# A change to a kernel

A Trainium2 kernel in Tile for eight cores. Each change is traced through the code before it is run; then its result is given, and at the end why.

## The inputs

From the reference program:

~~~python
kernel_name = 'mk_seq_preln_d1_jaxref_r8_81d390'
~~~

The reference program's inputs, by name, type and shape, before any split over the cores:

~~~text
L0_attn_x: bfloat16 [16, 256, 128]
L0_attn_Wq: bfloat16 [128, 128]
L0_attn_Wk: bfloat16 [128, 128]
L0_attn_Wv: bfloat16 [128, 128]
L0_attn_Wo: bfloat16 [128, 128]
L0_ffn_Wg: bfloat16 [128, 8]
L0_ffn_W1: bfloat16 [8, 128, 512]
L0_ffn_b1: bfloat16 [8, 512]
L0_ffn_W2: bfloat16 [8, 512, 128]
L0_ffn_b2: bfloat16 [8, 128]
L0_ffn_Ws1: bfloat16 [128, 512]
L0_ffn_bs1: bfloat16 [512]
L0_ffn_Ws2: bfloat16 [512, 128]
L0_ffn_bs2: bfloat16 [128]
~~~

## The kernel

This version passes the check below.

~~~python
import ml_dtypes
import numpy as np
from concourse import bass, mybir
F32 = mybir.dt.float32
BF = mybir.dt.bfloat16
AF = mybir.ActivationFunctionType
ALU = mybir.AluOpType
AX = mybir.AxisListType
ALL = ("core_a", "core_b", "hbm")
def input_shard_spec():
    return {"L0_attn_x": (ALL, None, None)}
def _consts():
    o = np.arange(128)
    same = (o[:, None] // 8) == (o[None, :] // 8)
    ident = np.eye(128)
    cen = ident - same / 8.0
    keep = o[None, :] % 8 != 7
    last = (o[:, None] % 8 == 7) & same
    cqm = cen * keep
    ckm = (ident - last) * keep
    bs = same & (o[None, :] % 8 == 7)
    tri = o[:, None] <= o[None, :]
    iota = np.broadcast_to(np.repeat(np.arange(1, 65), 8), (128, 512))
    hm = np.stack([o // 8 == i for i in range(16)], axis=1)
    ca = np.concatenate([cqm, cen, ckm, ident, bs], axis=1).astype(ml_dtypes.bfloat16)
    cb = np.concatenate([tri, iota], axis=1).astype(ml_dtypes.bfloat16)
    return ca, cb, hm.astype(np.float32)
def kernel(tc, ins, outs):
    with tc.manual_schedule():
        _body(tc, ins, outs)
def _body(tc, ins, outs):
    nc = tc.nc
    x = ins["L0_attn_x"]
    out = outs[0]
    ca_np, cb_np, hm_np = _consts()
    ca_d = nc.inline_tensor(ca_np, name="ca_d")
    cb_d = nc.inline_tensor(cb_np, name="cb_d")
    hm_d = nc.inline_tensor(hm_np, name="hm_d")
    pe, act, dve, pool = nc.tensor, nc.scalar, nc.vector, nc.gpsimd
    with tc.sbuf_pool(name="cst", bufs=1) as cst, tc.sbuf_pool(name="wk", bufs=2) as wk, tc.psum_pool(
        name="ps", bufs=1
    ) as ps:
        x_sb = cst.tile([128, 4, 128], BF, name="x_sb")
        xr = x.rearrange("b (p j) e -> p b j e", j=2)
        wraw = cst.tile([128, 4, 128], BF, name="wraw")
        ca = cst.tile([128, 640], BF, name="ca")
        cb = cst.tile([128, 640], BF, name="cb")
        hm = cst.tile([128, 16], F32, name="hm")
        w1 = cst.tile([128, 9, 512], BF, name="w1")
        wl = cst.tile([9, 512], BF, name="wl")
        nwl = nc.dram_tensor("nwl", [9, 512], BF)
        w2 = cst.tile([128, 8, 4, 128], BF, name="w2")
        ws2 = cst.tile([128, 4, 128], BF, name="ws2")
        wg = cst.tile([128, 8], BF, name="wg")
        wgl = cst.tile([128, 8], BF, name="wgl")
        b2c = cst.tile([9, 128], BF, name="b2c")
        half = cst.tile([128, 2], F32, name="half")
        ebase = cst.tile([128, 16], F32, name="ebase")
        wz = cst.tile([128, 512], BF, name="wz")
        neg1 = cst.tile([128, 2], F32, name="neg1")
        junk = cst.tile([128, 1], F32, name="junk")
        def rows(ap):
            return ap.partition_broadcast(128)
        W1, Ws1, Wg = ins["L0_ffn_W1"], ins["L0_ffn_Ws1"], ins["L0_ffn_Wg"]
        nc.sync.dma_start(out=x_sb[:, 0:2, :], in_=xr[:, 0])
        act.dma_start(out=wraw[:, 0, :], in_=ins["L0_attn_Wq"][:, :])
        nc.sync.dma_start(out=ca[:], in_=ca_d[:])
        act.dma_start(out=wraw[:, 1, :], in_=ins["L0_attn_Wk"][:, :])
        nc.sync.dma_start(out=hm[:], in_=hm_d[:])
        act.dma_start(out=wraw[:, 2, :], in_=ins["L0_attn_Wv"][:, :])
        nc.sync.dma_start(out=x_sb[:, 2:4, :], in_=xr[:, 1])
        act.dma_start(out=wraw[:, 3, :], in_=ins["L0_attn_Wo"][:, :])
        nc.sync.dma_start(out=cb[:], in_=cb_d[:])
        nc.sync.dma_start(out=wg[:], in_=Wg[:, :])
        nc.sync.dma_start(out=wgl[:], in_=rows(Wg[127, :]))
        nc.sync.dma_start(out=wl[0:8, :], in_=W1[:, 127, :])
        nc.sync.dma_start(out=wl[8:9, :], in_=Ws1[127:128, :])
        nc.sync.dma_start(out=ws2[:], in_=ins["L0_ffn_Ws2"].rearrange("(f c) h -> f c h", c=4))
        nc.sync.dma_start(out=b2c[0:8, :], in_=ins["L0_ffn_b2"][:, :])
        nc.sync.dma_start(out=b2c[8:9, :], in_=ins["L0_ffn_bs2"].rearrange("(c h) -> c h", c=1))
        nc.sync.dma_start(out=w1[127:128, 0:8, :], in_=ins["L0_ffn_b1"].rearrange("(c e) f -> c e f", c=1))
        nc.sync.dma_start(out=w1[127:128, 8, :], in_=ins["L0_ffn_bs1"].rearrange("(c f) -> c f", c=1))
        nc.sync.dma_start(out=w1[0:127, 8, :], in_=Ws1[0:127, :])
        def load_w1(lo, n):
            nc.sync.dma_start(out=w1[0:127, lo : lo + n, :], in_=W1[lo : lo + n, 0:127, :].rearrange("e h f -> h e f"))
        def load_w1l(lo, n):
            pool.dma_start(
                out=w1[0:127, lo : lo + n, :], in_=nwl[lo : lo + n, :].partition_broadcast(127), accum_op=ALU.add, max_dma_last_dim=4096
            )
        def load_w2(lo, n):
            nc.sync.dma_start(
                out=w2[:, lo : lo + n], in_=ins["L0_ffn_W2"][lo : lo + n].rearrange("e (f c) h -> f e c h", c=4)
            )
        cen, ident, bsm = ca[:, 128:256], ca[:, 384:512], ca[:, 512:640]
        tri, iota = cb[:, 0:128], cb[:, 128:640].rearrange("p (c e) -> p c e", e=8)
        def pm(shape, dt=F32):
            return ps.tile(shape, dt, name="pm", tag="pm", bufs=2)
        def sc_tile(shape, name):
            return ps.tile(shape, F32, name=name, tag="sc", bufs=2)
        dve.memset(wz[:], 0.0)
        pool.memset(half[:], -0.5)
        pool.memset(neg1[:], -1.0)
        va = [cst.tile([128, 2, 16, 9], BF, name=f"va{b}") for b in range(2)]
        xl2 = [cst.tile([128, 2, 128], BF, name=f"xl2_{b}") for b in range(2)]
        cwb = [cst.tile([128, 2, 9], BF, name=f"cwb{b}") for b in range(2)]
        for b in range(2):
            pool.memset(va[b][:, :, :, 8:9], 1.0)
            pool.memset(xl2[b][:, :, 127:128], 1.0)
            pool.memset(cwb[b][:, :, 8:9], 0.1)
        pool.memset(ebase[:], float(np.e))
        def warm(dst, n, cols=512):
            for _ in range(n):
                pe.matmul(dst[:, 0:cols], wz[:, 0:128], wz[:, 0:cols], start=True, stop=True)
        warmup = sc_tile([128, 1024], "warmup")
        warm(warmup, 8)
        wqk = cst.tile([128, 4, 128], BF, name="wqk")
        wvo = cst.tile([128, 2, 128], BF, name="wvo")
        wqd, wqc, wkc, wkd = (wqk[:, i, :] for i in range(4))
        wvt, wot = wvo[:, 0, :], wvo[:, 1, :]
        def ln_stats(srcs, rs, mv):
            st = wk.tile([128, 2, 6], F32, name="st")
            for j in range(2):
                dve.bn_stats(st[:, j, :], srcs[j])
            for j in range(2):
                dve.bn_aggr(mv[:, j, :], st[:, j, :])
            dve.tensor_scalar_add(rs[:], mv[:, :, 1], 1e-5)
            pool.tensor_tensor(rs[:], rs[:], half[:], op=ALU.pow)
        def ln_apply(dst, src, rs, mv, j):
            dve.tensor_scalar(dst, src, mv[:, j, 0:1], rs[:, j : j + 1], op0=ALU.subtract, op1=ALU.mult)
        QA = {}
        KM = [cst.tile([128, 16, 256], BF, name=f"km{b}") for b in range(2)]
        dve.memset(KM[0][:, 10:16, :], 0.0)
        QKV = {}
        def qkv(b):
            rs = wk.tile([128, 2], F32, name="rs")
            mv = wk.tile([128, 2, 2], F32, name="mv")
            ln_stats([x_sb[:, 2 * b + j, :] for j in range(2)], rs, mv)
            if b == 0:
                dve.memset(KM[1][:, 8:10, :], 0.0)
                pw = pm([128, 4, 128])
                pe.matmul(pw[:, 0:2, :].rearrange("p a b -> p (a b)"), wraw[:, 0, :], ca[:, 0:256], start=True, stop=True)
                pe.matmul(pw[:, 2:4, :].rearrange("p a b -> p (a b)"), wraw[:, 1, :], ca[:, 128:384], start=True, stop=True)
                act.copy(wqk[:], pw[:])
            yield
            xln = wk.tile([128, 2, 128], BF, name="xln")
            pt = pm([128, 256], BF)
            for j in range(2):
                ln_apply(xln[:, j, :], x_sb[:, 2 * b + j, :], rs, mv, j)
                pe.transpose(pt[:, j * 128 : (j + 1) * 128], xln[:, j, :], ident)
            xt = wk.tile([128, 256], BF, name="xt")
            dve.tensor_copy(xt[:], pt[:])
            if b == 0:
                pw2 = pm([128, 2, 128])
                for i in range(2):
                    pe.matmul(pw2[:, i, :], wraw[:, 2 + i, :], ident, start=True, stop=True)
                act.copy(wvo[:], pw2[:])
            yield
            pc = pm([128, 2, 256])
            for i, w in enumerate((wqc, wkc)):
                pe.matmul(pc[:, i, :], w, xt[:], start=True, stop=True)
            if b == 0:
                warm(warmup, 2)
            yield
            if b == 0:
                pa = [pm([128, 256]), ps.tile([128, 256], F32, name="pab", tag="py")]
            else:
                pat = pm([128, 2, 256])
                pa = [pat[:, i, :] for i in range(2)]
            sq = wk.tile([128, 2, 256], BF, name="sq")
            for i in (1, 0):
                act.activation(sq[:, i, :], pc[:, i, :], AF.Square, scale=float(1 / np.sqrt(7.0)))
            for i, w in ((1, wkd), (0, wqd)):
                pe.matmul(pa[i][:], w, xt[:], start=True, stop=False)
                pe.matmul(pa[i][:], bsm, sq[:, i, :], start=False, stop=True)
            if b == 0:
                warm(warmup, 3)
            qa = wk.tile([128, 256], BF, name="qa")
            km = KM[b]
            ka = wk.tile([128, 256], BF, name="ka")
            QA[b] = qa
            def mask(h):
                dve.tensor_scalar_mul(km[:, h, :], ka[:], hm[:, h : h + 1])
            if b == 0:
                act.copy(ka[:], pa[1][:])
            else:
                dve.tensor_copy(ka[:], pa[1][:])
            dve.tensor_copy(qa[:], pa[0][:])
            nd = 10 if b == 0 else 8
            if b == 0:
                for h in range(6):
                    mask(h)
            for h in range(nd, 16):
                nc.sync.dma_start(out=km[8 * h : 8 * h + 8, h, :], in_=ka[8 * h : 8 * h + 8, :])
            if b == 0:
                load_w1(0, 4)
                load_w1(4, 4)
                load_w1l(8, 1)
                load_w1l(0, 4)
                load_w1l(4, 4)
            else:
                load_w2(0, 4)
                load_w2(4, 4)
            yield
            p = pm([128, 2, 128])
            for j in range(2):
                pe.matmul(p[:, j, :], xt[:, j * 128 : (j + 1) * 128], wvt, start=True, stop=True)
            if b == 1:
                for h in range(4):
                    mask(h)
            dve.tensor_copy(va[b][:, :, :, 0:8], p[:].rearrange("p j (h d) -> p j h d", d=8))
            yield
            for h in range(6 if b == 0 else 4, nd):
                mask(h)
            yield
        def scores(b, s):
            sc = sc_tile([128, 2, 2, 256], "sc")
            for r in range(2):
                for kc in range(2):
                    pe.matmul(
                        sc[:, r, kc, :], KM[b][:, 2 * s + r, kc * 128 : kc * 128 + 128], QA[b][:], start=True, stop=True
                    )
            return sc
        def pv_mm(po, pt, b, s):
            for r in range(2):
                h = 2 * s + r
                for qc in range(2):
                    for kc in range(2):
                        pe.matmul(
                            po[:, qc, h, :],
                            pt[:, r, kc, qc * 128 : qc * 128 + 128],
                            va[b][:, kc, h, :],
                            start=kc == 0,
                            stop=kc == 1,
                        )
        def advance(gens, n=1):
            for _ in range(n):
                while gens:
                    try:
                        next(gens[0])
                        break
                    except StopIteration:
                        gens.pop(0)
        SC = {}
        def attn(b, gens, pace, pre=(0,) * 8, dummy=(0,) * 8):
            pob = ps.tile([128, 1024], F32, name="pob", tag="py")
            po = pob[:, 0:288].rearrange("p (q h d) -> p q h d", q=2, d=9)
            for s in range(8):
                g = 8 * b + s
                pt = wk.tile([128, 2, 2, 256], BF, name="pt", bufs=3)
                act.activation(pt[:], SC.pop(g)[:], AF.Exp, scale=0.125)
                for _ in range(pre[s]):
                    next(gens[0])
                if g + 2 < 16:
                    SC[g + 2] = scores((g + 2) // 8, (g + 2) % 8)
                pv_mm(po, pt, b, s)
                warm(pob[:, 512:1024], dummy[s])
                advance(gens, pace[s])
            return po, pob
        def norm(b, po):
            rc = wk.tile([128, 2, 16], F32, name="rc")
            dve.reciprocal(rc[:], po[:, :, :, 8])
            on = wk.tile([128, 2, 16, 8], BF, name="on")
            dve.tensor_tensor(
                on[:], po[:, :, :, 0:8], rc[:].unsqueeze(3).to_broadcast([128, 2, 16, 8]), op=ALU.mult
            )
            return on
        OT, XRES, XT2, XG, GT, CWT = {}, {}, {}, {}, {}, {}
        def route(b, on, split_dve):
            pt = pm([128, 256], BF)
            for j in range(2):
                pe.transpose(pt[:, j * 128 : (j + 1) * 128], on[:, j].rearrange("p h d -> p (h d)"), ident)
            ot = wk.tile([128, 256], BF, name="ot")
            OT[b] = ot
            dve.tensor_copy(ot[:], pt[:])
            yield
            p = pm([128, 2, 128])
            for j in range(2):
                pe.matmul(p[:, j, :], ident, x_sb[:, 2 * b + j, :], start=True, stop=False)
                pe.matmul(p[:, j, :], ot[:, j * 128 : (j + 1) * 128], wot, start=False, stop=True)
            rs = wk.tile([128, 2], F32, name="rs")
            mv = wk.tile([128, 2, 2], F32, name="mv")
            ln_stats([p[:, j, :] for j in range(2)], rs, mv)
            xres = cst.tile([128, 2, 128], F32, name=f"xres{b}")
            XRES[b] = xres
            dve.tensor_copy(xres[:], p[:])
            yield
            pt = pm([128, 256], BF)
            for j in range(2):
                ln_apply(xl2[b][:, j, 0:127], xres[:, j, 0:127], rs, mv, j)
                pe.transpose(pt[:, j * 128 : (j + 1) * 128], xl2[b][:, j, :], ident)
            xt2 = cst.tile([128, 256], BF, name=f"xt2{b}")
            XT2[b] = xt2
            dve.tensor_copy(xt2[:], pt[:])
            yield
            pl = pm([128, 2, 8])
            for t in range(2):
                pe.matmul(pl[:, t, :], xt2[:, t * 128 : (t + 1) * 128], wg[:], start=True, stop=True)
            mx = wk.tile([128, 2, 8], F32, name="mx")
            for t in range(2):
                dve.max(mx[:, t, :], pl[:, t, :])
            mk = wk.tile([128, 2, 8], BF, name="mk")
            dve.tensor_tensor(mk[:], pl[:], mx[:, :, 1:2].to_broadcast([128, 2, 8]), op=ALU.is_ge)
            mkw = wk.tile([128, 2, 8], F32, name="mkw")
            pool.tensor_scalar_add(mkw[:], mk[:], 1e-9)
            ex = wk.tile([128, 2, 8], F32, name="ex")
            dve.tensor_tensor(ex[:], pl[:], mx[:, :, 0:1].to_broadcast([128, 2, 8]), op=ALU.subtract)
            yield
            pp = pm([128, 2, 8])
            pe.matmul(
                pp[:].rearrange("p j e -> p (j e)"), tri, mk[:].rearrange("p j e -> p (j e)"), start=True, stop=True
            )
            sl = wk.tile([128, 2, 8], BF, name="sl")
            dve.tensor_tensor(sl[:], pp[:], mk[:], op=ALU.mult)
            g = cst.tile([128, 2, 64, 8], BF, name=f"g{b}")
            xg = cst.tile([128, 8, 2, 64], BF, name=f"xg{b}")
            XG[b] = xg
            for j in range(2):
                dve.tensor_tensor(
                    g[:, j], iota, sl[:, j, :].unsqueeze(1).to_broadcast([128, 64, 8]), op=ALU.is_equal
                )
            yield
            pge = []
            for j in range(2):
                pg = pm([128, 64, 8])
                pe.matmul(
                    pg[:].rearrange("p c e -> p (c e)"), xl2[b][:, j, :], g[:, j].rearrange("p c e -> p (c e)"), start=True, stop=True
                )
                pge.append(pg[:].rearrange("p c e -> p e c"))
                yield
            if b == 0:
                dve.tensor_copy(xg[:, :, 0, :], pge[0])
                act.copy(xg[:, :, 1, :], pge[1])
            else:
                for lo in (0, 4):
                    for j in range(2):
                        dve.tensor_copy(xg[:, lo : lo + 4, j, :], pge[j][:, lo : lo + 4, :])
            yield
            pool.tensor_tensor(
                ex[:].rearrange("p j e -> p (j e)"), ebase[:], ex[:].rearrange("p j e -> p (j e)"), op=ALU.pow
            )
            yield
            exw = wk.tile([128, 2, 8], F32, name="exw")
            exm = wk.tile([128, 2, 8], F32, name="exm")
            den = wk.tile([128, 2, 1], F32, name="den")
            cw = cwb[b]
            if b == 0:
                pool.tensor_tensor(exw[:], ex[:], mkw[:], op=ALU.mult)
                pool.tensor_tensor(exm[:], ex[:], mk[:], op=ALU.mult)
                pool.tensor_tensor(exw[:, :, 0:4], exw[:, :, 0:4], exw[:, :, 4:8], op=ALU.add)
                pool.tensor_tensor(exw[:, :, 4:6], exw[:, :, 0:2], exw[:, :, 2:4], op=ALU.add)
                pool.tensor_tensor(den[:], exw[:, :, 4:5], exw[:, :, 5:6], op=ALU.add)
                pool.tensor_tensor(den[:, :, 0], den[:, :, 0], neg1[:], op=ALU.pow)
                pool.tensor_tensor(cw[:, :, 0:8], exm[:], den[:].to_broadcast([128, 2, 8]), op=ALU.mult)
            else:
                dve.tensor_tensor(exw[:], ex[:], mkw[:], op=ALU.mult)
                dve.tensor_tensor(exm[:], ex[:], mk[:], op=ALU.mult)
                dve.reduce_sum(den[:, :, 0], exw[:], axis=AX.X)
                dve.reciprocal(den[:], den[:])
                dve.tensor_tensor(cw[:, :, 0:8], exm[:], den[:].to_broadcast([128, 2, 8]), op=ALU.mult)
            yield
            gw = cst.tile([128, 2, 64, 8], BF, name=f"gw{b}")
            for j in range(2):
                (dve if j in split_dve else pool).tensor_tensor(
                    gw[:, j], g[:, j], cw[:, j, 0:8].unsqueeze(1).to_broadcast([128, 64, 8]), op=ALU.mult
                )
            yield
            ptr = pm([128, 8, 128], BF)
            for e in range(8):
                for j in range(2):
                    pe.transpose(ptr[64 * j : 64 * j + 64, e, :], gw[:, j, :, e], ident)
            gt = cst.tile([128, 8, 128], BF, name=f"gt{b}")
            GT[b] = gt
            dve.tensor_copy(gt[:], ptr[:])
            yield
            pct = pm([9, 2, 128], BF)
            for j in range(2):
                pe.transpose(pct[:, j, :], cw[:, j, :], ident)
            cwt = cst.tile([9, 2, 128], BF, name=f"cwt{b}")
            CWT[b] = cwt
            dve.tensor_copy(cwt[:], pct[:])
            yield
        MINE = [cst.tile([128, 2, 128], BF, name=f"mine{b}") for b in range(2)]
        class Moe:
            def __init__(self, b):
                self.b, self.ph, self.a = b, {}, {}
            def sh(self):
                self.acs = wk.tile([128, 4, 256], BF, name="acs")
                ph = sc_tile([128, 4, 256], "ph")
                for c in range(4):
                    pe.matmul(
                        ph[:, c, :], w1[:, 8, :].rearrange("p (f c) -> p c f", c=4)[:, c, :], XT2[self.b][:], start=True, stop=True
                    )
                act.activation(self.acs[:], ph[:], AF.Silu)
            def fc1(self, ep):
                ph = sc_tile([128, 2, 4, 128], "ph")
                for k in range(2):
                    for c in range(4):
                        pe.matmul(
                            ph[:, k, c, :],
                            w1[:, 2 * ep + k, :].rearrange("p (f c) -> p c f", c=4)[:, c, :],
                            XG[self.b][:, 2 * ep + k].rearrange("p j c -> p (j c)"),
                            start=True,
                            stop=True,
                        )
                a = wk.tile([128, 2, 4, 128], BF, name="act", bufs=3)
                act.activation(a[:], ph[:], AF.Silu)
                self.a[ep] = a
            def pos(self, e):
                ep, k = divmod(e, 2)
                return k * 4 + ep
            def fc2(self, ep):
                if ep == 0:
                    self.py = ps.tile([128, 8, 128], F32, name="py", tag="py")
                    self.ysb = wk.tile([128, 8, 128], BF, name="ysb")
                a = self.a.pop(ep)
                for k in range(2):
                    e = 2 * ep + k
                    for c in range(4):
                        pe.matmul(self.py[:, self.pos(e), :], a[:, k, c, :], w2[:, e, c, :], start=c == 0, stop=c == 3)
            def ysb_copy(self, ep):
                ysb, py = (t[:].rearrange("p (k e) h -> p k e h", k=2)[:, :, ep, :] for t in (self.ysb, self.py))
                if self.b == 1 and ep == 3:
                    dve.tensor_copy(ysb[:, 0, :], py[:, 0, :])
                    dve.tensor_copy(ysb[:, 1, :], py[:, 1, :])
                else:
                    dve.tensor_copy(ysb, py)
            def comb(self, es, first, last):
                b = self.b
                gt, cwt = GT[b], CWT[b]
                if first:
                    self.pj = [pm([128, 128]) for j in range(2)]
                    for j in range(2):
                        pe.matmul(self.pj[j][:], cwt[:, j, :], b2c[:], start=True, stop=False)
                        if b == 1:
                            pe.matmul(self.pj[j][:], ident, x_sb[:, 2 * b + j, :], start=False, stop=False)
                            pe.matmul(self.pj[j][:], OT[b][:, j * 128 : (j + 1) * 128], wot, start=False, stop=False)
                        for c in range(4):
                            pe.matmul(
                                self.pj[j][:], self.acs[:, c, j * 128 : j * 128 + 128], ws2[:, c, :], start=False, stop=False
                            )
                for e in es:
                    for j in range(2):
                        pe.matmul(
                            self.pj[j][:],
                            gt[64 * j : 64 * j + 64, e, :],
                            self.ysb[64 * j : 64 * j + 64, self.pos(e), :],
                            start=False,
                            stop=last and e == es[-1],
                        )
                if last and b == 1:
                    dve.tensor_copy(MINE[b][:, 0, :], self.pj[0][:])
                    act.copy(MINE[b][:, 1, :], self.pj[1][:])
                elif last:
                    for j in range(2):
                        dve.tensor_tensor(MINE[b][:, j, :], self.pj[j][:], XRES[b][:, j, :], op=ALU.add)
        def prep_small():
            dve.tensor_tensor(wg[:], wg[:], wgl[:], op=ALU.subtract)
            dve.tensor_scalar_mul(ws2[:], ws2[:], 0.1)
            yield
        q0, q1 = qkv(0), qkv(1)
        next(q0)
        next(q0)
        next(q1)
        dve.memset(KM[1][:, 10:16, :], 0.0)
        pool.tensor_scalar_mul(wl[:], wl[:], -1.0)
        pool.dma_start(out=nwl[:, :], in_=wl[:])
        next(q0)
        next(q0)
        SC[0] = scores(0, 0)
        SC[1] = scores(0, 1)
        next(q0)
        next(q1)
        next(q0)
        po0, _ = attn(0, [q1, prep_small()], [1, 0, 1, 1, 1, 1, 0, 0])
        on0 = norm(0, po0)
        r0 = route(0, on0, ())
        po1, pob = attn(1, [r0], [1, 1, 0, 0, 0, 0, 0, 1], pre=[0, 0, 0, 0, 1, 1, 1, 1], dummy=[0, 0, 0, 0, 0, 0, 0, 0])
        act.activation(junk[:], half[:, 0:1], AF.Silu)
        every = [cst.tile([128, 8, 256], BF, name=f"every{b}") for b in range(2)]
        outr = out.rearrange("(r b) (p j) e -> b p r (j e)", b=2, j=2)
        with tc.collective(replica_groups=[list(range(8))], shared_outs=[e[:] for e in every], sems=2) as cc:
            def send(b):
                inc = cc.remote_dma_broadcast_einops(
                    every[b][:], MINE[b][:].rearrange("p j e -> p (j e)"), remote_sem=cc.sems[b], repeat="R p f -> S p R f"
                )
                cc.wait_inc(cc.sems[b], inc, acquire=[every[b][:]])
            m0, m1 = Moe(0), Moe(1)
            next(r0)
            on1 = norm(1, po1)
            r1 = route(1, on1, (0, 1))
            next(r0)
            m0.sh()
            next(r1)
            m0.fc1(0)
            next(r1)
            m0.fc1(1)
            m0.fc2(0)
            m0.fc1(2)
            next(r0)
            next(r1)
            m0.fc2(1)
            m0.ysb_copy(0)
            next(r1)
            m0.fc1(3)
            next(r1)
            next(r0)
            m1.sh()
            next(r1)
            next(r1)
            m0.fc2(2)
            next(r1)
            m1.fc1(0)
            m0.ysb_copy(1)
            m0.ysb_copy(2)
            next(r1)
            m0.fc2(3)
            m0.ysb_copy(3)
            m1.fc1(1)
            next(r0)
            next(r0)
            m1.fc2(0)
            m1.fc1(2)
            m1.ysb_copy(0)
            next(r1)
            next(r1)
            m0.comb(range(8), True, True)
            send(0)
            m1.fc2(1)
            m1.fc1(3)
            m1.ysb_copy(1)
            next(r1)
            next(r1)
            m1.fc2(2)
            m1.ysb_copy(2)
            m1.comb((0, 1, 2, 3), True, False)
            m1.fc2(3)
            m1.ysb_copy(3)
            m1.comb((4, 5), False, False)
            m1.comb((6, 7), False, True)
            send(1)
        for b in range(2):
            nc.sync.dma_start(out=outr[b], in_=every[b][:])
~~~

## The check

Each version is built for the chip and then run in the instruction-level simulator with its race detector on. The run must end, and the outputs must be finite and agree with the reference within bounds. A version can fail by a data race, a semaphore race, a deadlock, NaN or inf, wrong values, a read of memory that it has not written, or a refusal by the build. The simulator fills memory that was never written with NaN and refuses most reads of bytes that still belong to an earlier tile. Tile gives a tile its slot at its first write; tiles of one tag take their slots in the order in which the code first writes them, while other ready work may be reordered; a deadlock over slots is found when the kernel is built.

## Change 1, to the kernel above

~~~diff
--- before.py
+++ after.py
@@ -2,6 +2,7 @@
 import numpy as np
 from concourse import bass, mybir
 F32 = mybir.dt.float32
+I32 = mybir.dt.int32
 BF = mybir.dt.bfloat16
 AF = mybir.ActivationFunctionType
 ALU = mybir.AluOpType
@@ -57,6 +58,7 @@
         half = cst.tile([128, 2], F32, name="half")
         ebase = cst.tile([128, 16], F32, name="ebase")
         wz = cst.tile([128, 512], BF, name="wz")
+        ones = cst.tile([128, 1], BF, name="ones")
         neg1 = cst.tile([128, 2], F32, name="neg1")
         junk = cst.tile([128, 1], F32, name="junk")
         def rows(ap):
@@ -100,6 +102,7 @@
         dve.memset(wz[:], 0.0)
         pool.memset(half[:], -0.5)
         pool.memset(neg1[:], -1.0)
+        pool.memset(ones[:], 1.0)
         va = [cst.tile([128, 2, 16, 9], BF, name=f"va{b}") for b in range(2)]
         xl2 = [cst.tile([128, 2, 128], BF, name=f"xl2_{b}") for b in range(2)]
         cwb = [cst.tile([128, 2, 9], BF, name=f"cwb{b}") for b in range(2)]
@@ -127,7 +130,7 @@
             pool.tensor_tensor(rs[:], rs[:], half[:], op=ALU.pow)
         def ln_apply(dst, src, rs, mv, j):
             dve.tensor_scalar(dst, src, mv[:, j, 0:1], rs[:, j : j + 1], op0=ALU.subtract, op1=ALU.mult)
-        QA = {}
+        QA, KA = {}, {}
         KM = [cst.tile([128, 16, 256], BF, name=f"km{b}") for b in range(2)]
         dve.memset(KM[0][:, 10:16, :], 0.0)
         QKV = {}
@@ -177,7 +180,7 @@
             qa = wk.tile([128, 256], BF, name="qa")
             km = KM[b]
             ka = wk.tile([128, 256], BF, name="ka")
-            QA[b] = qa
+            QA[b], KA[b] = qa, ka
             def mask(h):
                 dve.tensor_scalar_mul(km[:, h, :], ka[:], hm[:, h : h + 1])
             if b == 0:
@@ -264,7 +267,7 @@
                 on[:], po[:, :, :, 0:8], rc[:].unsqueeze(3).to_broadcast([128, 2, 16, 8]), op=ALU.mult
             )
             return on
-        OT, XRES, XT2, XG, GT, CWT = {}, {}, {}, {}, {}, {}
+        OT, XRES, XT2, XG, GT, CWT, GW = {}, {}, {}, {}, {}, {}, {}
         def route(b, on, split_dve):
             pt = pm([128, 256], BF)
             for j in range(2):
@@ -311,6 +314,9 @@
             )
             sl = wk.tile([128, 2, 8], BF, name="sl")
             dve.tensor_tensor(sl[:], pp[:], mk[:], op=ALU.mult)
+            vf = vflag[:, 16 * b : 16 * b + 16].rearrange("p (j e) -> p j e", j=2)
+            pool.tensor_scalar(vf, sl[:], 64.0, 4.0, op0=ALU.is_gt, op1=ALU.mult)
+            pool.tensor_tensor(vf, vf, mk[:], op=ALU.add)
             g = cst.tile([128, 2, 64, 8], BF, name=f"g{b}")
             xg = cst.tile([128, 8, 2, 64], BF, name=f"xg{b}")
             XG[b] = xg
@@ -359,6 +365,7 @@
                 dve.tensor_tensor(cw[:, :, 0:8], exm[:], den[:].to_broadcast([128, 2, 8]), op=ALU.mult)
             yield
             gw = cst.tile([128, 2, 64, 8], BF, name=f"gw{b}")
+            GW[b] = gw
             for j in range(2):
                 (dve if j in split_dve else pool).tensor_tensor(
                     gw[:, j], g[:, j], cw[:, j, 0:8].unsqueeze(1).to_broadcast([128, 64, 8]), op=ALU.mult
@@ -453,6 +460,142 @@
                 elif last:
                     for j in range(2):
                         dve.tensor_tensor(MINE[b][:, j, :], self.pj[j][:], XRES[b][:, j, :], op=ALU.add)
+        vflag = cst.tile([128, 34], BF, name="vflag")
+        fsum = cst.tile([1, 1], I32, name="fsum")
+        def guard_qk(b):
+            big = wk.tile([128, 256], BF, name="big")
+            dve.tensor_tensor(big[:], QA[b][:], KA[b][:], op=ALU.max)
+            bmx = wk.tile([128, 1], F32, name="bmx")
+            dve.reduce_max(bmx[:], big[:], axis=AX.X)
+            pool.tensor_scalar(vflag[:, 32 + b : 33 + b], bmx[:], 20.0, None, op0=ALU.is_gt)
+        def guard_sum():
+            pf = pm([1, 34])
+            pe.matmul(pf[:], ones[:, 0:1], vflag[:], start=True, stop=True)
+            with nc.allow_low_precision("integers below 2**24"):
+                dve.reduce_sum(fsum[:], pf[:], axis=AX.X)
+            return nc.values_load(fsum[0:1, 0:1], min_val=0, max_val=1 << 20)
+        def slow(b):
+            onr = wk.tile([128, 2, 16, 8], BF, name="s_on", bufs=1)
+            with tc.For_i(0, 16, 1) as h:
+                S = sc_tile([128, 2, 256], "s_sc")
+                for qc in range(2):
+                    pe.matmul(
+                        S[:, qc, :], QA[b][:, qc * 128 : qc * 128 + 128], KM[b][:, bass.ds(h, 1), :].rearrange("p o k -> p (o k)"), start=True, stop=True
+                    )
+                m = wk.tile([128, 2, 1], F32, name="s_m", bufs=1)
+                dve.reduce_max(m[:, :, 0], S[:], axis=AX.X)
+                sd = wk.tile([128, 2, 256], F32, name="s_sd", bufs=1)
+                dve.tensor_tensor(sd[:], S[:], m[:].to_broadcast([128, 2, 256]), op=ALU.subtract)
+                P = wk.tile([128, 2, 256], BF, name="s_p", bufs=1)
+                act.activation(P[:], sd[:], AF.Exp, scale=0.125)
+                pT = pm([128, 2, 256], BF)
+                for kc in range(2):
+                    for qc in range(2):
+                        pe.transpose(pT[:, kc, qc * 128 : qc * 128 + 128], P[:, qc, kc * 128 : kc * 128 + 128], ident)
+                ps_ = wk.tile([128, 2, 256], BF, name="s_pt", bufs=1)
+                dve.tensor_copy(ps_[:], pT[:])
+                po = pm([128, 2, 9])
+                for qc in range(2):
+                    for kc in range(2):
+                        pe.matmul(
+                            po[:, qc, :],
+                            ps_[:, kc, qc * 128 : qc * 128 + 128],
+                            va[b][:, kc, bass.ds(h, 1), :].rearrange("p o d -> p (o d)"),
+                            start=kc == 0,
+                            stop=kc == 1,
+                        )
+                rc = wk.tile([128, 2, 1], F32, name="s_rc", bufs=1)
+                dve.reciprocal(rc[:], po[:, :, 8:9])
+                dve.tensor_tensor(
+                    onr[:, :, bass.ds(h, 1), :].rearrange("p q o d -> p q (o d)"), po[:, :, 0:8], rc[:].to_broadcast([128, 2, 8]), op=ALU.mult
+                )
+            pt = pm([128, 256], BF)
+            for j in range(2):
+                pe.transpose(pt[:, j * 128 : (j + 1) * 128], onr[:, j].rearrange("p h d -> p (h d)"), ident)
+            ot = wk.tile([128, 256], BF, name="s_ot", bufs=1)
+            dve.tensor_copy(ot[:], pt[:])
+            p = pm([128, 2, 128])
+            for j in range(2):
+                pe.matmul(p[:, j, :], ident, x_sb[:, 2 * b + j, :], start=True, stop=False)
+                pe.matmul(p[:, j, :], ot[:, j * 128 : (j + 1) * 128], wot, start=False, stop=True)
+            rs = wk.tile([128, 2], F32, name="rs")
+            mv = wk.tile([128, 2, 2], F32, name="mv")
+            ln_stats([p[:, j, :] for j in range(2)], rs, mv)
+            acc = wk.tile([128, 2, 128], F32, name="s_acc", bufs=1)
+            dve.tensor_copy(acc[:], p[:])
+            pt = pm([128, 256], BF)
+            xl = wk.tile([128, 2, 128], BF, name="s_xl", bufs=1)
+            pool.memset(xl[:], 1.0)
+            for j in range(2):
+                ln_apply(xl[:, j, 0:127], acc[:, j, 0:127], rs, mv, j)
+                pe.transpose(pt[:, j * 128 : (j + 1) * 128], xl[:, j, :], ident)
+            xt = wk.tile([128, 256], BF, name="s_xt", bufs=1)
+            dve.tensor_copy(xt[:], pt[:])
+            pl = pm([128, 2, 8])
+            for t in range(2):
+                pe.matmul(pl[:, t, :], xt[:, t * 128 : (t + 1) * 128], wg[:], start=True, stop=True)
+            lg = wk.tile([128, 2, 2, 8], F32, name="s_lg", bufs=1)
+            dve.tensor_copy(lg[:, 0], pl[:])
+            m = wk.tile([128, 2, 1], F32, name="s_m1", bufs=1)
+            m0_ = wk.tile([128, 2, 1], F32, name="s_m0", bufs=1)
+            v = wk.tile([128, 2, 8], F32, name="s_v", bufs=1)
+            sel = wk.tile([128, 2, 2, 8], F32, name="s_sel", bufs=1)
+            i8 = iota[:, 0:8, 0].unsqueeze(1).to_broadcast([128, 2, 8])
+            for r in range(2):
+                mm = m0_ if r == 0 else m
+                dve.reduce_max(mm[:, :, 0], lg[:, r], axis=AX.X)
+                dve.tensor_tensor(v[:], lg[:, r], mm[:].to_broadcast([128, 2, 8]), op=ALU.is_equal)
+                dve.scalar_tensor_tensor(v[:], v[:], -100.0, i8, op0=ALU.mult, op1=ALU.add)
+                dve.tensor_reduce(m[:, :, 0], v[:], axis=AX.X, op=ALU.min)
+                dve.tensor_tensor(sel[:, r], v[:], m[:].to_broadcast([128, 2, 8]), op=ALU.is_equal)
+                if r == 0:
+                    dve.scalar_tensor_tensor(lg[:, 1], sel[:, 0], -1e30, lg[:, 0], op0=ALU.mult, op1=ALU.add)
+            pool.tensor_tensor(sel[:, 0], sel[:, 0], sel[:, 1], op=ALU.add)
+            dve.tensor_tensor(v[:], lg[:, 0], m0_[:].to_broadcast([128, 2, 8]), op=ALU.subtract)
+            act.activation(lg[:, 0], v[:], AF.Exp)
+            pool.tensor_scalar_add(lg[:, 1], sel[:, 0], 1e-9)
+            dve.tensor_tensor(lg[:, 1], lg[:, 1], lg[:, 0], op=ALU.mult)
+            dve.reduce_sum(m[:, :, 0], lg[:, 1], axis=AX.X)
+            dve.reciprocal(m[:], m[:])
+            cwf = wk.tile([128, 2, 9], F32, name="s_cwf", bufs=1)
+            cws = wk.tile([128, 2, 9], BF, name="s_cws", bufs=1)
+            pool.memset(cwf[:], 1.0)
+            pool.memset(cws[:], 0.1)
+            dve.tensor_tensor(v[:], lg[:, 0], sel[:, 0], op=ALU.mult)
+            dve.tensor_tensor(cwf[:, :, 0:8], v[:], m[:].to_broadcast([128, 2, 8]), op=ALU.mult)
+            dve.tensor_copy(cws[:, :, 0:8], cwf[:, :, 0:8])
+            pct = pm([9, 2, 128], BF)
+            for j in range(2):
+                pe.transpose(pct[:, j, :], cws[:, j, :], ident)
+            cwt = wk.tile([9, 2, 128], BF, name="s_cwt", bufs=1)
+            dve.tensor_copy(cwt[:], pct[:])
+            p = pm([128, 2, 128])
+            for j in range(2):
+                pe.matmul(p[:, j, :], cwt[:, j, :], b2c[:], start=True, stop=True)
+            dve.tensor_tensor(acc[:], acc[:], p[:], op=ALU.add)
+            def expert(e, w2e):
+                ph = sc_tile([128, 4, 256], "s_ph")
+                for c in range(4):
+                    pe.matmul(
+                        ph[:, c, :], w1[:, bass.ds(e, 1), :].rearrange("p o (f c) -> p c (o f)", c=4)[:, c, :], xt[:], start=True, stop=True
+                    )
+                a = wk.tile([128, 4, 256], BF, name="s_a", bufs=1)
+                act.activation(a[:], ph[:], AF.Silu)
+                py = pm([128, 2, 128])
+                for j in range(2):
+                    for c in range(4):
+                        pe.matmul(py[:, j, :], a[:, c, j * 128 : j * 128 + 128], w2e(c), start=c == 0, stop=c == 3)
+                for j in range(2):
+                    dve.scalar_tensor_tensor(
+                        acc[:, j, :], py[:, j, :], cwf[:, j, bass.ds(e, 1)], acc[:, j, :], op0=ALU.mult, op1=ALU.add
+                    )
+            with tc.For_i(0, 8, 1) as e:
+                expert(e, lambda c: w2[:, bass.ds(e, 1), c, :].rearrange("p o h -> p (o h)"))
+            expert(8, lambda c: ws2[:, c, :])
+            if b == 0:
+                dve.tensor_copy(XRES[0][:], acc[:])
+            else:
+                dve.tensor_copy(x_sb[:, 2:4, :], acc[:])
         def prep_small():
             dve.tensor_tensor(wg[:], wg[:], wgl[:], op=ALU.subtract)
             dve.tensor_scalar_mul(ws2[:], ws2[:], 0.1)
@@ -473,6 +616,8 @@
         next(q0)
         po0, _ = attn(0, [q1, prep_small()], [1, 0, 1, 1, 1, 1, 0, 0])
         on0 = norm(0, po0)
+        guard_qk(0)
+        guard_qk(1)
         r0 = route(0, on0, ())
         po1, pob = attn(1, [r0], [1, 1, 0, 0, 0, 0, 0, 1], pre=[0, 0, 0, 0, 1, 1, 1, 1], dummy=[0, 0, 0, 0, 0, 0, 0, 0])
         act.activation(junk[:], half[:, 0:1], AF.Silu)
@@ -523,6 +668,12 @@
             m1.ysb_copy(0)
             next(r1)
             next(r1)
+            fv = guard_sum()
+            with tc.If(fv > 1024):
+                for z in (GW[1], XG[1], m1.a[1], m1.a[2], m1.ysb, m1.acs, cwb[1], OT[1], GT[0], m0.ysb, m0.acs, CWT[0]):
+                    pool.memset(z[:], 0.0)
+                slow(0)
+                slow(1)
             m0.comb(range(8), True, True)
             send(0)
             m1.fc2(1)
~~~

### Trace

1. The diff, in order.
 - `I32` alias is added.
 - `ones` [128,1] BF in `cst`, with `pool.memset(ones[:], 1.0)`.
 - `KA` keeps each `ka`. `GW` keeps each `gw`.
 - `route` step 5 gains two Pool ops writing `vflag[:, 16b:16b+16]`.
 - `vflag` [128,34] BF and `fsum` [1,1] I32 are added.
 - `guard_qk`, `guard_sum` and `slow` are new functions. They use tags `pm`, `sc`, `rs`, `mv`, `st`, `big`, `bmx` and `s_*`.
 - `guard_qk(0)` and `guard_qk(1)` run after `norm(0, po0)`.
 - Before `m0.comb`: `fv = guard_sum()`, then `tc.If(fv > 1024)` with twelve memsets and two `slow` calls.

2. Is `vflag` bound and fully written before the matmul reads it? `route` names `vflag` above its assignment, but `route` is a generator that first runs after `r0 = route(0, on0, ())`, well past `vflag = cst.tile(...)`. Its route writes sit in segment 5, counting yields: ot 1, xres 2, xt2 3, ex 4, g 5, pg 6 and 7, xg 8, pow 9, cw 10, gw 11, gt 12, cwt 13. In `attn(1)`, r0 advances 1+1+4+1 = 7 segments, so columns 0..15 are written. r1 takes 1, 2, 3, 4, 5, then 6 and 7, 8, 9, 10 and 11 before `guard_sum`, so columns 16..31 are written. `guard_qk` writes columns 32 and 33. All 34 columns are covered.

3. Does the normal sum stay out of the branch? `mk` has two ones per token: 128 partitions × 2 × 2 × 2 batches = 1024. The test is `> 1024`, so it is false unless a flag fires or top-2 values tie. `sl` above 64 adds 4; such a slot has no match in `iota` (1..64), so the fast path would drop it. 64 and 65 are exact in bf16, and so is the flag value 5. Products with ones accumulate in fp32 exactly. The result lies within `max_val=1 << 20`.

4. Operand legality of the guard. `pool.tensor_scalar(vf, sl[:], ...)` and the add read `sl`, `mk` and `vflag`, all SBUF; `bmx` is SBUF too. The Trainium skill's PSUM page forbids GpSimd any PSUM operand, and none is given here. The matmul has K=128, M=1, N=34, all bf16, into `pf` [1,34]: 136 bytes of one bank. The reduction to int32 reads PSUM on VectorE and is wrapped in `allow_low_precision`. The two Pool ops on `vf` touch the same partitions with the same core, and tile tracking covers the dependence.

5. Are the kept tiles still alive? `qa` and `ka` have two slots in `wk` and two allocations in all, so neither is recycled. `guard_qk(1)` needs `QA[1]`: `attn(0)` calls `scores(1, 0)` at s=6, so q1 has passed that point. `big` and `bmx` have two slots and two uses.

6. Are the memset names present at the If? r1 has done 11 segments, so `GW[1]`, `XG[1]` and `OT[1]` exist. r0's in-block advances are six, giving 13, so `GT[0]` and `CWT[0]` exist. `m1.fc2(0)` popped a[0] and made `ysb`; `fc1(1)` and `fc1(2)` put a[1] and a[2], neither popped yet. `acs` has two slots, for m0 and m1. No KeyError follows.

7. PSUM slots: can the new tiles wait on a live tile? `pm` has two slots. By the If, `pge`, r0's `ptr` and `pct` have been copied out, and `pf` is consumed by the reduction; `self.pj` is taken only in the later `comb`. `sc` tiles of `fc1(2)` end with their Silu. `py` stays live across the If, with ep 0 written and others pending, but `slow` allocates its own `py` under `pm`. In `slow`, `pT` then `po` per trip fill two slots and each is read before reuse. `s_ph` is 4 KiB, the same as the existing `sc` tiles. Total banks stay 2 + 4 + 2 = 8. No cycle is found.

8. Dynamic indices. h runs 0, 7, 15 on `KM` with 16 heads and `va` with 16; e runs 0, 4, 7 on `w1`, `w2` and `cwf`, then static 8 on `w1` (9) and `cwf` (9). The merge `(o f)` in `w1` has step 4 over 128, with o of size 1, so it is one run. Every access is inside its tensor, and dim 0 stays the partition dim.

9. If the branch is taken, are values kept? `S` uses `QA` as stationary, giving queries on partitions; the max is subtracted before Exp; `P` is transposed back for PV. Rank selection uses index - 100 at the maxima and takes the minimum, so ties choose the first expert. `cws` column 8 is 0.1 for the shared bias, `cwf` column 8 is 1.0 with `ws2` already scaled by 0.1. Afterwards m0 adds zeros to `XRES[0]`; m1 adds `x_sb[:, 2:4]`, zero OT and zero expert terms, and zero `cwb[1]` yields a zero `cwt`. `XG[1]` zero makes fc1(3) Silu(0)=0. This is consistent, apart from one bf16 rounding of the residual.

10. Can the branch break cross-core order? Both sends lie outside the If, and no DMA or remote semaphore sits inside, so cores that differ in `fv` still issue the same sends. `fsum` is an ordinary tile, so the register load follows the reduction by tracking. The simulator sees both arms closed before `m0.comb`.

11. Space: additions are roughly 15 KiB per partition over a base well under 120 KiB, with 208 KiB usable by the Trainium skill's SBUF page; growth is small against that.

12. Forecast. The riskiest new access is the conditional block that writes tiles used on both sides of it, inside the collective. Its tiles exist (step 6), its slots are free (step 7), and `fv > 1024` is false at the count of 1024 (step 3). What is left is builder treatment of a loop within an If within the collective, which the lines do not show as a fault. A pass is expected.

Verdict before the run: it passes the check (chance of passing: 72 in 100).

### Result

The version passed the check.

## Why change 1 passed

A near version read memory that it had not written, or went out of bounds:

~~~text
concourse.bass_interp.WorkerFailure: Worker process crashed during simulation: 1 (exit code 1), 2 (exit code 1), 3 (exit code 1), 4 (exit code 1), 5 (exit code 1), 6 (exit code 1), 7 (exit code 1), 8 (exit code 1)
Worker 1 raised RuntimeError: Attempt to read data for sbuf tensor vflag_175 (id: 36) accessed memory that's partially uninitialized
(The other workers' errors are in this exception's `raised`, and on stderr.)
~~~

From that version to this one:

~~~diff
--- before.py
+++ after.py
@@ -601,8 +601,4 @@
             dve.tensor_scalar_mul(ws2[:], ws2[:], 0.1)
             yield
-            guard_qk(0)
-            yield
-            guard_qk(1)
-            yield
         q0, q1 = qkv(0), qkv(1)
         next(q0)
@@ -619,6 +615,8 @@
         next(q1)
         next(q0)
-        po0, _ = attn(0, [q1, prep_small()], [1, 0, 1, 1, 1, 1, 1, 0])
+        po0, _ = attn(0, [q1, prep_small()], [1, 0, 1, 1, 1, 1, 0, 0])
         on0 = norm(0, po0)
+        guard_qk(0)
+        guard_qk(1)
         r0 = route(0, on0, ())
         po1, pob = attn(1, [r0], [1, 1, 0, 0, 0, 0, 0, 1], pre=[0, 0, 0, 0, 1, 1, 1, 1], dummy=[0, 0, 0, 0, 0, 0, 0, 0])
~~~

The change could most easily break on column 33 of `vflag`. `guard_sum` reads all 34 columns in `pe.matmul(pf[:], ones[:, 0:1], vflag[:], ...)`, and only `guard_qk(1)` writes column 33. In this version the plain calls `guard_qk(0)` and `guard_qk(1)` follow `norm(0, po0)`, so both always run. The two `route` generators have written columns 0..31 by the time `guard_sum` runs: r0 has done 13 segments and r1 11, and the `vf` writes are in segment 5.

In the near version the guards sat in `prep_small` behind yields. When `attn(0)` starts, q1 has four of its six yields left. The pace `[1, 0, 1, 1, 1, 1, 1, 0]` gives six advances: four finish q1, the fifth pops it and runs the `wg`/`ws2` segment, and the sixth runs `guard_qk(0)`. No advance is left for `guard_qk(1)`, so column 33 stays unwritten. That fits "vflag_175 ... partially uninitialized"; the message names the tensor but not the column, which the count supplies. The rule here, from the check's description and the message, is that this matmul may not read unwritten bytes.

The new pace sums to five, enough for the first `prep_small` segment. The slow arm's numerics are not known to have been run.

On a chip. No chip run of this version is shown, and a pass in the simulator leaves that open.

The trace in hindsight. The forecast was right, and step 2 decided it by accounting for all 34 columns, though it took columns 32 and 33 from the direct calls without weighing the generator pacing that broke the near version.

Step 3 is false where it says "or top-2 values tie": a tie of first and second still leaves two ones per token; a tie of second and third is what lifts the sum above 1024.

Step 11's "roughly 15 KiB" is high, since the printed shapes add about 11 KiB, but its conclusion stands. Step 10's last sentence says what the simulator sees, which no line shows; its argument rests on both sends lying outside the `If`, which the code does show. The pass settles step 12's doubt that the builder takes a loop inside an If inside the collective. It does not settle step 9, since no output shows the slow arm taken.

To carry over. When a reader takes a whole tile whose columns are filled by generator segments, count the advances against the yields left and confirm each column's writer runs before the read.
